# A change to a kernel

A Trainium2 kernel in raw Bass. Each change is traced through the code before it is run; then its result is given, and at the end why.

## The inputs

From the reference program:

~~~python
kernel_name = 'mk_perceiver_d1_seqx_r8_75bda9'
~~~

The reference program's inputs, by name, type and shape:

~~~text
x: float32 [16, 64, 128]
ctx_1024: float32 [16, 1601, 128]
L0_xattn_ln1_g: float32 [128]
L0_xattn_ln1_b: float32 [128]
L0_xattn_ln2_g: float32 [128]
L0_xattn_ln2_b: float32 [128]
L0_xattn_Wq: float32 [128, 1024]
L0_xattn_Wkv: float32 [128, 2048]
L0_xattn_Wo: float32 [1024, 128]
L0_attn_Wq: float32 [256, 128]
L0_attn_Wk: float32 [256, 128]
L0_attn_Wv: float32 [256, 128]
L0_attn_Wo: float32 [128, 256]
L0_attn_lq1: float32 [16, 8]
L0_attn_lk1: float32 [16, 8]
L0_attn_lq2: float32 [16, 8]
L0_attn_lk2: float32 [16, 8]
L0_attn_rms_scale: float32 [16]
L0_ffn_gate_w: float32 [8, 128]
L0_ffn_gate_b: float32 [8]
L0_ffn_expert_w: float32 [8, 128, 128]
L0_ffn_expert_b: float32 [8, 128]
~~~

## The kernel

This version passes the check below. Parts that the changes do not touch are left out, as marked.

~~~python
import concourse.bass as bass
from concourse import mybir
from contextlib import ExitStack
F32 = mybir.dt.float32
F16 = mybir.dt.float16
BF16 = mybir.dt.bfloat16
ALU = mybir.AluOpType
ACT = mybir.ActivationFunctionType
AX = mybir.AxisListType
B, NQ, D = 16, 64, 128
NCTX = 1601
H, DH = 16, 64
COLS = H * NQ
FULL = NCTX // 128
REST = NCTX - FULL * 128
TILES = FULL + 1
UNITS = TILES
LAT = TILES - 1
KEPT = REST - 1
LEFT = FULL * 128 + KEPT
assert KEPT + NQ == 128
HALF = COLS // 2
# ... lines 23 to 33 left out
        self.off = off
    def plus(self, d):
        return Turn(self.off + d)
# ... lines 37 to 39 left out
    def __init__(self, sem, per=1, start=0):
        self.sem, self.per, self.start = sem, per, start
    def upto(self, turn, k=0):
        return turn.plus(-self.start).times(self.per, k + 1)
MAXIMA = 32
# ... lines 45 to 47 left out
for _k in range(8):
    M_ORDER += LONG[2 * _k + 6:2 * _k + 8] + SHORT[_k:_k + 1]
M_ORDER += LONG[22:24]
assert sorted(M_ORDER) == sorted(LONG + SHORT)
# ... lines 52 to 70 stand in the diff
        order += early + ([("ol", 0), ("ol", 1)] if u == LATENTS_AT else []) + late
    return {item: n % 2 for n, item in enumerate(order)}
BANK = bank_of_items()
assert BANK[("ol", 0)] != BANK[("ol", 1)]
# ... lines 75 to 80 left out
PREP = ("q", "m", "mt")
OWN = ("lf", "lt")
assert BANK[("pj", 0)] == 0
def rows_of(t):
    return 128 if t < FULL else REST
def perceiver(nc, x, ctx_in, ln1_g, ln1_b, ln2_g, ln2_b, Wq, Wkv, Wo, aWq, aWk, aWv, aWo,
              lq1, lk1, lq2, lk2, rms_scale, gate_w, gate_b, expert_w, expert_b, out):
    es = ExitStack()
    with es:
        def sb(name, shape, dt=F32):
            return es.enter_context(nc.sbuf_tensor(name, shape, dt))
        def sem(name, per=1, start=0):
            return Signal(es.enter_context(nc.semaphore(name)), per, start)
# ... lines 94 to 100 stand in the diff
        region = sb("region", [128, 10 * 1024])
        def part(start, size, dt=F32):
            v = region[:, start:start + size]
# ... lines 104 to 110 left out
        q_hi = [part(2048 * p, 1024, F16) for p in range(2)]
        q_lo = [part(2048 * p + 1024, 1024, F16) for p in range(2)]
        p_hi = [part(4096 + 1024 * k, 512, F16) for k in range(NPB)]
        p_lo = [part(4608 + 1024 * k, 512, F16) for k in range(NPB)]
        o_sb = part(8192, 2048).rearrange("p (k n) -> p k n", k=2)
        E = [part(2048 * p, 2048).rearrange("p (g c k n) -> p g c k n", g=4, c=2, k=2) for p in range(2)]
        ET = [part(4096 + 2048 * p, 2048).rearrange("p (r h n) -> p r h n", r=4, h=4) for p in range(2)]
        prod = [part(8192 + 1024 * p, 1024).rearrange("p (e o) -> p e o", o=D) for p in range(2)]
# ... lines 119 to 121 left out
        G_hi = sb("G_hi", [128, H, 256], F16)
        G_lo = sb("G_lo", [128, H, 256], F16)
        WO_hi = sb("WO_hi", [128, H, 256], F16)
        WO_lo = sb("WO_lo", [128, H, 256], F16)
# ... lines 126 to 131 left out
        lx = sb("lx", [128, TB, D])
        lk = [sb(f"lk{k}", [128, TB, D], F16) for k in range(2)]
        lk_even = [sb(f"lk_even{k}", [128, TB, D], F16) for k in range(2)]
        lT_hi = sb("lT_hi", [128, B * NQ], F16)
        lT_lo = sb("lT_lo", [128, B * NQ], F16)
        cT_hi = [sb(f"cT_hi{p}", [128, NQ], F16) for p in range(2)]
        cT_lo = [sb(f"cT_lo{p}", [128, NQ], F16) for p in range(2)]
        ck_hi = [sb(f"ck_hi{p}", [128, D], F16) for p in range(2)]
        ck_lo = [sb(f"ck_lo{p}", [128, D], F16) for p in range(2)]
        raw = [sb(f"raw{p}", [128, TILES, D]) for p in range(2)]
        xk = [sb(f"xk{p}", [128, 2, TILES, D], F16) for p in range(2)]
        xk_hi, xk_lo = ([xk[p][:, k] for p in range(2)] for k in range(2))
        xT = [sb(f"xT{p}", [128, 2, TILES * 128], F16) for p in range(2)]
# ... lines 145 to 154 stand in the diff
        sm = sb("sm", [128, 8, 16])
        stc = sb("stc", [128, TILES, 6])
        smc = sb("smc", [128, 8, TILES])
        mhalf = sb("mhalf", [128, 16])
        mx = sb("mx", [128, 8, 4])
        m16 = sb("m16", [128, 8], F16)
        xres = raw[0][:, 0:TB, :]
        hn = raw[1][:, 0:TB, :]
        hT = xk[0][:].rearrange("p k t d -> p (k t d)")[:, 0:2 * B * NQ].bitcast(F32)
# ... lines 164 to 177 left out
        mask = sb("mask", [128, NQ], BF16)
# ... lines 179 to 183 left out
        o_hi = sb("o_hi", [128, 2, COLS], F16)
        o_lo = ew[:].rearrange("p e o -> p (e o)").bitcast(F16).rearrange("p (c n) -> p c n", c=2)
        eb = sb("eb", [NE, 128])
        inv_dram = nc.dram_tensor("inv_dram", (2, COLS), F32, kind="Internal").ap()
        S = es.enter_context(nc.psum_tensor("S", [128, 4, 512], F32))
        OA = es.enter_context(nc.psum_tensor("OA", [128, 2, 512], F32))
        WW = es.enter_context(nc.psum_tensor("WW", [128, 2, 512], F32))
        W = [WW[:, k, :] for k in range(2)]
# ... lines 192 to 240 left out
        pv_done = sem("pv_done", UNITS)
        oa_free = sem("oa_free")
        pe_item = {k: sem("pe_" + k, n) for k, n in
# ... lines 244 to 250 stand in the diff
        left_low = sem("left_low")
        left_row_in = sem("left_row_in")
        left_x_in = [sem(f"left_x_in{p}") for p in range(2)]
# ... lines 254 to 263 left out
        o_hi_done = sem("o_hi_done", 2)
        o_split = sem("o_split", 2)
# ... lines 266 to 292 left out
        fold_banks = [W[0][:, 0:256], W[1][:, 0:256], OA[:, 0, 0:256], OA[:, 1, 0:256]]
# ... lines 294 to 327 left out
        def stats_combine(P, n, link, half=0.5, st=st, sm=sm, scale=1.0, eps=EPS):
# ... lines 329 to 336 left out
            return nc.vector.tensor_scalar(c(7), c(6), scale / D, eps, ALU.mult, ALU.add)
# ... lines 338 to 340 left out
        def token_group(t, turn, g):
            if g < 3:
                return t[turn.off % 2][:, 4 * g:4 * g + 4, 1:D]
            return t[turn.off % 2][0:REST, FULL:TILES, 1:D]
# ... lines 345 to 348 left out
        def transposes(sp, turn):
# ... lines 350 to 352 left out
            if turn.off >= 2:
                sp.wait_ge(s_done.sem, s_done.upto(turn.plus(-2), LAT))
# ... lines 355 to 360 left out
        def left_columns(sp, turn):
            p = turn.off % 2
            if turn.off >= 2:
                sp.wait_ge(pv_done.sem, pv_done.upto(turn.plus(-2), LEFT_AT - 1))
            sp.dma_start(left_x[p][0:2, :], xk[p][KEPT:REST, :, FULL, :]).then_inc(left_x_in[p].sem, 16)
            sp.dma_start(left_x[p][2:3, :], xk_hi[p][KEPT:REST, FULL, :]).then_inc(left_x_in[p].sem, 16)
        def left_rows(sp, turn):
            sp.wait_ge(free["lt"].sem, free["lt"].upto(turn))
            if turn.off > 0:
                sp.wait_ge(pv_done.sem, pv_done.upto(turn.plus(-1), LEFT_AT - 1))
            for k, first in enumerate((0, 0, 8)):
                sp.dma_start(left_row[k:k + 1, :].rearrange("o (r n) -> o r n", n=128), left_pT[first:first + 8, :])\
                  .then_inc(left_row_in.sem, 16)
        def inverse_rows(sp, turn):
# ... lines 375 to 379 left out
            sp.wait_ge(inv_row.sem, landed(turn))
            sp.dma_start(rb[:], row.rearrange("(o n) -> o n", o=1).to_broadcast([128, COLS])).then_inc(rb_in.sem, 16)
        def denominators(eng, vec, turn):
# ... lines 383 to 388 stand in the diff
                eng.wait_ge(rb_in.sem, landed(turn))
                vec.tensor_tensor(o_sb[:, 0, cols], o_sb[:, 0, cols], rb[:, cols], ALU.mult)
                vec.tensor_tensor(o_sb[:, 1, cols], o_sb[:, 1, cols], rb[:, cols], ALU.mult)\
                  .then_inc(o_normed.sem, 1)
        def outputs_low(eng, vec, turn):
            for k in range(2):
                cols = slice(k * HALF, (k + 1) * HALF)
                eng.wait_ge(o_hi_done.sem, o_hi_done.upto(turn, k))
                vec.tensor_tensor(o_lo[:, :, cols], o_sb[:, :, cols], o_hi[:, :, cols], ALU.subtract)\
                  .then_inc(o_split.sem, 1)
# ... lines 399 to 416 left out
        xb = attnT[:].rearrange("p (t d) -> p t d", d=D)
# ... lines 418 to 423 left out
        ex_mm, ex_bias, ex_xb, ex_scaled, ex_summed, ex_even, ex_odd, ex_out = (
            sem("ex_" + n) for n in ("mm", "bias", "xb", "scaled", "summed", "even", "odd", "out"))
# ... lines 426 to 429 left out
        LAST = Turn(B - 1)
        LAST_OUT = {("pj", 0): OA[:, 1, :]}
# ... lines 432 to 473 left out
        def early_columns_out(act):
            wait(act, "ht", Turn(0))
            act.wait_ge(pv_done.sem, pv_done.upto(LAST.plus(-1), TILES - 1))
# ... lines 477 to 539 left out
        def small_weights_tensor(pe, g):
# ... lines 541 to 553 left out
            if g == 2:
                pe.wait_ge(free["q"].sem, free["q"].upto(Turn(0), 3))
# ... lines 556 to 573 left out
        def wait(eng, name, turn):
            eng.wait_ge(ta[name].sem, ta[name].upto(turn))
# ... lines 576 to 597 left out
        def tail_vector(dve, link):
# ... lines 599 to 657 left out
            def gating(g):
# ... lines 659 to 668 left out
                def first_choice():
                    largest(L(0), L(1), L(2), 0, 1)
                    nc.vector.tensor_tensor(L(8), L(0), bc(G1(0), NE), ALU.subtract).then_inc(ta["gexp_in"].sem, 1)
# ... lines 672 to 682 left out
            def weigh_experts(t, half):
# ... lines 684 to 690 left out
                if half == 1:
                    dve.wait_ge(ex_bias.sem, t + 1)
                    nc.vector.tensor_tensor(xb[:, t, :], W[t % 2][:, 0:128], xb[:, t, :], ALU.add).then_inc(ex_odd.sem, 1)
            def add_bias(t):
                dve.wait_ge(ex_bias.sem, t + 1)
                nc.vector.tensor_tensor(xb[:, t, :], W[t % 2][:, 0:128], xres[:, t, :], ALU.add).then_inc(ex_xb.sem, 1)
# ... lines 697 to 770 left out
        def queries(act, t, src):
            wait(act, "projqk", t)
            nc.scalar.copy(Qs[t.off % 2][:].rearrange("p c n -> p (c n)"), src).then_inc(ta["q"].sem, 1)
        def values(act, t, src):
# ... lines 775 to 778 left out
                wait(act, "pv", t.plus(-2))
            v = src.rearrange("p (j h d) -> p j h d", j=2, h=SH)
            for a in range(2):
# ... lines 782 to 788 stand in the diff
                nc.scalar.activation(e, e, ACT.Exp, scale=SD ** -0.5).then_inc(ta["exp"].sem, 1)
            def weights(t, r):
                act.wait_ge(ta["et"].sem, ta["et"].upto(t, r))
                if t.off >= 2 and r == 0:
                    wait(act, "pv", t.plus(-2))
                nc.scalar.copy(ET[t.off % 2][:, r].rearrange("p h n -> p (h n)"), OA[:, r % 2, :])\
                  .then_inc(ta["et_out"].sem, 1)
            def side_copies(n):
                wait(act, "side0", side(n))
                if n <= TB:
                    ins = nc.scalar.copy(OcT[:].rearrange("p c n -> p (c n)"), OA[:, 0, 0:256])
                if n == H_SIDE:
                    ins = nc.scalar.copy(hT[:, 128 * EARLY:128 * TB], OA[:, 0, 384:512])
                if h2_tiles(n):
                    t, w = h2_tiles(n)[0], 128 * len(h2_tiles(n))
                    ins = nc.scalar.copy(hT[:, 128 * t:128 * t + w], OA[:, 0, 256:256 + w])
# ... lines 805 to 809 left out
            def gate_columns(g):
                wait(act, "gates_t", Turn(g))
                for bank, at, t, n in gate_places(g):
                    ins = nc.scalar.copy(gT[:, 128 * t:128 * (t + n)], W[bank][0:NE, at:at + 128 * n])
                ins.then_inc(ta["gt"].sem, 1)
            def scale_experts(t):
# ... lines 816 to 818 left out
                for e in range(NE):
                    ins = nc.scalar.activation(prod[t // 2 % 2][:, e, :],
                                               expert_banks(t)[e // 4][:, D * (e % 4):D * (e % 4) + D],
                                               ACT.Copy, scale=lg[:, 7, t, e:e + 1])
# ... lines 823 to 829 stand in the diff
                if m > 1:
                    side_copies(m - 1)
                if m - 1 == PJ_SIDE:
                    projected(LAST)
                if m + 2 < TB:
                    queries(act, t.plus(2), W[0][:, 0:256])
                if 0 < m < TB - 1:
                    values(act, t.plus(1), W[1])
# ... lines 838 to 845 left out
                if m == 1:
                    for k in range(2):
                        outputs_high(LAST, k)
# ... lines 849 to 867 left out
        def project_values(t, dst):
            for j in range(2):
                cols = hT[:, 128 * t.off + 64 * j:128 * t.off + 64 * j + 64]
                for a in range(2):
                    ins = nc.tensor.matmul(dst[64 * a:64 * a + 64, 256 * j:256 * j + 256], cols, wvaT[:],
# ... lines 873 to 880 left out
        def tail_tensor(pe, side_item, weigh):
            mm = nc.tensor.matmul
# ... lines 883 to 937 left out
            def side_products(n):
                wait(pe, "side0_out", side(n))
                if n == PJ_SIDE:
                    pe.wait_ge(free["pj"].sem, free["pj"].upto(LAST))
# ... lines 942 to 984 left out
            pe.wait_ge(lo_done.sem, lo_done.upto(LAST, LAT - 1))
            self_scores(Turn(0), 0)
            pe.wait_ge(lo_done.sem, lo_done.upto(LAST, LAT))
# ... lines 988 to 991 left out
            for m in range(TB):
# ... lines 993 to 1001 left out
                if m == 0:
                    pe.wait_ge(oa_free.sem, oa_free.upto(LAST))
                    pe.wait_ge(free["ol"].sem, free["ol"].upto(LAST, 1))
# ... lines 1005 to 1046 left out
        def _(sp):
# ... lines 1048 to 1067 left out
            sp.dma_start(gbias[:], gate_b.rearrange("(o e) -> o e", o=1).to_broadcast([128, NE])).then_inc(ld_a.sem, 16)
# ... lines 1069 to 1073 left out
            for k in range(2):
                sp.dma_start(lk_even[k][NQ:128], lk[k][0:NQ]).then_inc(ld_lk.sem, 16)
# ... lines 1076 to 1087 left out
            sp.wait_ge(free["pj"].sem, free["pj"].upto(LAST))
# ... lines 1089 to 1095 left out
        def _(dve):
            chain = [0]
            def link(ins):
                chain[0] += 1
                ins.then_inc(dve_link.sem, 1)
                dve.wait_ge(dve_link.sem, chain[0])
# ... lines 1102 to 1119 left out
            def split_high(turn, g):
# ... lines 1121 to 1124 left out
                if g == 0 and turn.off > 0:
                    dve.wait_ge(normed.sem, normed.upto(turn))
                    if turn.off >= 2:
                        dve.wait_ge(pv_done.sem, pv_done.upto(turn.plus(-2), TILES - 1))
                nc.vector.tensor_copy(token_group(xk_hi, turn, g), token_group(raw, turn, g)).then_inc(split_hi.sem, 1)
            nc.vector.memset(ones[:], 1.0).then_inc(warm.sem, 1)
            nc.vector.memset(st[:], 0.0)
# ... lines 1132 to 1138 stand in the diff
            for k in range(2):
                ins = nc.vector.tensor_scalar(fold[:, k, :], ident[:], gb[:, 2 * k:2 * k + 1], None, ALU.mult)
            link(ins)
# ... lines 1142 to 1155 left out
            for t in range(TB):
                ins = nc.vector.tensor_scalar(lx[:, t, :], lx[:, t, :], sm[:, 0, t:t + 1], sm[:, 1, t:t + 1],
                                              ALU.subtract, ALU.mult)
# ... lines 1159 to 1171 left out
            def amax_map(k):
                dve.wait_ge(ev_w.sem, FOLDS + 8 * k + 8)
                g = G[:, 8 * k:8 * k + 8]
                link(nc.vector.tensor_tensor(g[:, :, 128:129], g[:, :, 128:129], g[:, :, 0:1], ALU.subtract))
# ... lines 1176 to 1184 left out
            nc.vector.tensor_tensor(lT_lo[:, 0:128], lat_out(0), lT_hi[:, 0:128], ALU.subtract).then_inc(lat_lo.sem, 1)
# ... lines 1186 to 1196 left out
            nc.vector.tensor_tensor(lT_lo[:, 128:B * NQ], S[:, 0:2, :].rearrange("p a n -> p (a n)")[:, 128:B * NQ],
                                    lT_hi[:, 128:B * NQ], ALU.subtract).then_inc(lat_lo.sem, 1)
            for k in range(2):
                dve.wait_ge(g_hi_rdy.sem, k + 1)
                nc.vector.scalar_tensor_tensor(chunk(G_lo, k), chunk(G, k), sigma[:, 1:2], chunk(G_hi, k),
                                               ALU.mult, ALU.subtract).then_inc(g_rdy.sem, 1)
# ... lines 1203 to 1212 left out
            def first_maxima(n):
                r, k = MAX_ROWS[n]
                width = 2 * 512 if k == 0 else 512 + REST + NQ
# ... lines 1216 to 1218 left out
            def queries_low(turn, c):
                dve.wait_ge(q_hi_done.sem, q_hi_done.upto(turn, c))
                cols = slice(c * HALF, (c + 1) * HALF)
                p = turn.off % 2
                nc.vector.tensor_tensor(q_lo[p][:, cols], W[BANK[("q", c)]], q_hi[p][:, cols], ALU.subtract)\
                  .then_inc(free["q"].sem, 1)
            def maxima(turn, n):
# ... lines 1226 to 1229 left out
                width = 512 if c < 3 else REST + NQ
                nc.vector.tensor_reduce(mx[:, r, c:c + 1], W[BANK[("m", n)]][:, 0:width], AX.X, ALU.max)\
                  .then_inc(free["m"].sem, 1)
                if n == MAXIMA - 1:
                    dve.wait_ge(free["m"].sem, free["m"].upto(turn, n))
                    dve.wait_ge(pe_item["mt"].sem, pe_item["mt"].upto(turn.plus(-1), 1))
                    nc.vector.tensor_reduce(m16[:], mx[:], AX.X, ALU.max, negate=True).then_inc(m16_done.sem, 1)
            def low_part(turn, u):
# ... lines 1238 to 1240 left out
                nc.vector.tensor_tensor(p_lo[k], src, p_hi[k], ALU.subtract).then_inc(lo_done.sem, 1)
            def left_scores(turn):
                dve.wait_ge(pe_item["lf"].sem, pe_item["lf"].upto(turn))
                parts = W[BANK[("lf", 0)]][:, 0:32].rearrange("p (r c) -> p r c", c=4)[:, :, 0:3]
                nc.vector.tensor_reduce(left_s[:], parts, AX.X, ALU.add).then_inc(free["lf"].sem, 1)
            def left_low_part(turn):
                dve.wait_ge(left_exp.sem, left_exp.upto(turn))
                nc.vector.tensor_tensor(left_p[:, 8:16], left_e[:], left_p[:, 0:8], ALU.subtract)\
                  .then_inc(left_low.sem, 1)
            def slot(b, prep=True, post=True, stats=True):
                nxt = b.plus(1)
                for u in range(UNITS):
# ... lines 1253 to 1264 stand in the diff
                        reciprocals(dve, b.plus(-1))
                    low_part(b, u)
                    if b.off == 0 and u == 4:
# ... lines 1268 to 1270 left out
                    if b is LAST:
                        early_variances(dve, link, u)
                    if b is LAST and u == H_AT - 2:
                        normalise_tiles(dve, range(0, 4))
                    if b is LAST and u == H_AT - 1:
                        normalise_tiles(dve, range(4, EARLY)).then_inc(ta["h"].sem, 1)
                    if b is LAST and u == TILE0_AT:
                        keys(dve, Turn(0), W[0][:, 256:512])
                    if b is LAST and u == KEYS1_AT:
                        keys(dve, Turn(1), W[0][:, 256:512])
                    if prep and u < 2:
                        split_high(nxt, 2 * u)
                        split_high(nxt, 2 * u + 1)
            queries_low(Turn(0), 0)
            first_maxima(0)
            statistics_next(6, TILES)
            queries_low(Turn(0), 1)
# ... lines 1288 to 1294 left out
            queries_low(Turn(0), 2)
# ... lines 1296 to 1298 left out
            queries_low(Turn(0), 3)
# ... lines 1300 to 1304 left out
            nc.vector.tensor_reduce(m16[:], mx[:], AX.X, ALU.max, negate=True).then_inc(m16_done.sem, 1)
            small_weights_vector(dve, 0)
            small_weights_vector(dve, 1)
            slot(Turn(0), post=False)
# ... lines 1309 to 1312 left out
            slot(LAST, prep=False, stats=False)
            tail_vector(dve, link)
        @block.gpsimd
        def _(pool):
# ... lines 1317 to 1328 left out
            nc.gpsimd.tensor_copy(ident16[:], ident[:]).then_inc(consts.sem, 1)
# ... lines 1330 to 1334 left out
            for j in range(2):
                pool.wait_ge(consts.sem, 2 + j)
                nc.gpsimd.affine_select(out=mask[64 * j:64 * j + 64, :], in_=mask[64 * j:64 * j + 64, :],
                                        compare_op=ALU.is_ge, fill=-3e38, base=0,
                                        pattern=[[-1, NQ]], channel_multiplier=1).then_inc(consts.sem, 1)
# ... lines 1340 to 1352 left out
                  .then_inc(rstd_ctx.sem, 1)
            def split_tokens(turn):
                for g in range(GROUPS):
# ... lines 1356 to 1361 stand in the diff
                return (lk if turn.off % 2 else lk_even)[k][NQ:128, turn.off // 2, :]
            def current_T(turn):
                p = turn.off % 2
                if turn.off >= 2:
                    pool.wait_ge(s_done.sem, s_done.upto(turn.plus(-2), LAT))
                nc.gpsimd.tensor_copy(cT_hi[p][:], at64(lT_hi, turn))
                nc.gpsimd.tensor_copy(cT_lo[p][:], at64(lT_lo, turn)).then_inc(curT.sem, 1)
            def current_k(turn):
                p = turn.off % 2
                if turn.off >= 2:
                    pool.wait_ge(pv_done.sem, pv_done.upto(turn.plus(-2), LAT))
# ... lines 1373 to 1375 left out
                nc.gpsimd.tensor_copy(ck_hi[p][NQ:128], at_batch(0, turn))
                nc.gpsimd.tensor_copy(ck_lo[p][NQ:128], at_batch(1, turn)).then_inc(curk.sem, 1)
                pool.wait_ge(curk.sem, curk.upto(turn))
            def slot(b, prep=True, post=True, stats=True):
                if prep:
                    current_T(b.plus(1))
                    split_tokens(b.plus(1))
                    if b.off == 0:
                        current_k(b)
# ... lines 1385 to 1390 stand in the diff
                    inverse_deviation(pool, 1)
                if post:
                    normalise_outputs(pool, nc.gpsimd, b.plus(-1))
# ... lines 1394 to 1406 left out
            for k in range(2, 4):
                pool.wait_ge(g_hi_rdy.sem, k + 1)
                nc.gpsimd.tensor_tensor(chunk(G_lo, k), chunk(G, k), chunk(G_hi, k), ALU.subtract)\
# ... lines 1410 to 1426 left out
            for g in range(WO_GROUPS):
# ... lines 1428 to 1430 left out
                nc.gpsimd.tensor_tensor(wo_slice(WO_lo, g), wo32[g % 4], wo_slice(WO_hi, g), ALU.subtract)\
                  .then_inc(wo_lo_done.sem, 1)
            pool.wait_ge(lk_hi_done.sem, 1)
            nc.gpsimd.tensor_tensor(lk[1][:], lx[:], lk[0][:], ALU.subtract).then_inc(lk_done.sem, 1)
            pool.wait_ge(lk_done.sem, 1)
            slot(Turn(0), post=False)
# ... lines 1437 to 1443 left out
        def _(act):
            act.dma_start(wq_sb, Wq).then_inc(ld_wq.sem, 16)
            act.dma_start(wkv_sb[:, 0:H * DH], Wkv[:, 0:H * DH]).then_inc(ld_wk.sem, 16)
            def evict(n):
                act.wait_ge(pe_w.sem, n + 1)
                if n < FOLDS:
                    hp, kind = n // 2, n % 2
                    dst = (wqT[:, hp, :], wkT[:, hp, :])[kind]
                    ins = nc.scalar.copy(dst, fold_bank(n)[:, 128:256] if kind == 0 else fold_bank(n))
# ... lines 1453 to 1465 left out
            def evict_values(k):
                act.wait_ge(v_folded.sem, k + 1)
                nc.scalar.copy(wvT[:, 2 * k:2 * k + 2].rearrange("p n c -> p (n c)"), OA[:, k % 2, :])\
                  .then_inc(v_evicted.sem, 1)
            def latents_high(k):
                act.wait_ge(lat_t.sem, k + 1)
                cols = slice(0, 128) if k == 0 else slice(128, B * NQ)
                src = lat_out(0) if k == 0 else S[:, 0:2, :].rearrange("p a n -> p (a n)")[:, cols]
                nc.scalar.copy(lT_hi[:, cols], src).then_inc(lat_hi.sem, 1)
            def map_scaled(k):
                nc.scalar.activation(chunk(G, k), chunk(G, k), ACT.Copy, scale=sigma[:, 1:2]).then_inc(g_scaled.sem, 1)
            def map_high(k):
                if k < 2:
                    ins = nc.scalar.activation(chunk(G_hi, k), chunk(G, k), ACT.Copy, scale=sigma[:, 1:2])
                else:
                    act.wait_ge(g_scaled.sem, k - 1)
                    ins = nc.scalar.copy(chunk(G_hi, k), chunk(G, k))
                ins.then_inc(g_hi_rdy.sem, 1)
            def output_map_out(g):
# ... lines 1485 to 1494 left out
                nc.scalar.copy(wo_slice(WO_hi, g), wo32[g % 4]).then_inc(wo_hi_done.sem, 1)
            def outputs_high(turn, k):
                act.wait_ge(o_normed.sem, o_normed.upto(turn, k))
                cols = slice(k * HALF, (k + 1) * HALF)
                nc.scalar.copy(o_hi[:, :, cols], o_sb[:, :, cols]).then_inc(o_hi_done.sem, 1)
            def queries_high(turn, c):
# ... lines 1501 to 1506 stand in the diff
                  .then_inc(free["mt"].sem, 1)
            def exponentials_high(turn, u):
                k = pbuf(turn, u)
                act.wait_ge(s_done.sem, s_done.upto(turn, u))
                if not (turn.off == 0 and u < NPB):
                    act.wait_ge(pv_done.sem, pv_done.upto(turn, u - NPB))
# ... lines 1513 to 1517 left out
            def left_exponentials(turn):
                act.wait_ge(free["lf"].sem, free["lf"].upto(turn))
                nc.scalar.activation(left_p[:, 0:8], left_s[:], ACT.Exp, scale=sigma[:, 0:1])
                nc.scalar.activation(left_e[:], left_s[:], ACT.Exp, scale=sigma[:, 0:1]).then_inc(left_exp.sem, 1)
            def left_turned(turn):
                act.wait_ge(pe_item["lt"].sem, pe_item["lt"].upto(turn))
                if turn.off > 0:
                    act.wait_ge(left_row_in.sem, turn.times(48))
# ... lines 1526 to 1550 stand in the diff
                    early, late = PLAN[u]
                    if b.off == 0 and u == 3:
                        act.wait_ge(wo_lo_done.sem, WO_GROUPS)
                    if b.off == 0 and u == 6:
# ... lines 1555 to 1574 stand in the diff
                        queries(act, Turn(0), W[0][:, 0:256])
                        values(act, Turn(0), W[1])
                    if b is LAST and u == KEYS1_AT:
                        queries(act, Turn(1), W[0][:, 0:256])
                    if b is LAST and u == VALUES1_AT:
                        values(act, Turn(1), W[1])
# ... lines 1581 to 1606 left out
            nc.scalar.copy(lk[0][:], lx[:]).then_inc(lk_hi_done.sem, 1)
            for k in range(2):
                shift_row(Turn(0), k)
            slot(Turn(0), post=False)
            for b in range(1, B - 3):
                slot(Turn(b))
# ... lines 1613 to 1619 stand in the diff
            pe.wait_ge(warm.sem, 1)
            for _ in range(WARM):
                mm(S[:, 3, :], ones[:], ones[:].unsqueeze(1).to_broadcast([128, 4, 128]), start=True, stop=True)
            pe.wait_ge(ld_gb.sem, 64)
# ... lines 1624 to 1628 left out
            for n in range(FOLDS):
                hp, kind = n // 2, n % 2
# ... lines 1631 to 1634 left out
                w = (wq_sb, wkv_sb)[kind][:, 128 * hp:128 * hp + 128]
                mm(fold_bank(n), w, fold[:].rearrange("p k d -> p (k d)"), start=True, stop=True)\
# ... lines 1637 to 1642 left out
            for n in range(FOLDS, FOLDS + H):
                h = n - FOLDS
                pe.wait_ge(ev_w.sem, max(n - 3, FOLDS))
                r = slice(64 * (h % 2), 64 * (h % 2) + 64)
                mm(fold_bank(n), wqT[r, h // 2, :], wkT[r, h // 2, :], start=True, stop=True).then_inc(pe_w.sem, 1)
            def fold_values(k):
# ... lines 1649 to 1652 left out
                for j in range(2):
                    at = H * DH + 128 * (2 * k + j)
                    ins = mm(OA[:, k % 2, 256 * j:256 * j + 256], wkv_sb[:, at:at + 128],
# ... lines 1656 to 1674 left out
            def first_maxima(n):
# ... lines 1676 to 1688 left out
                else:
                    if r == 0:
                        pe.wait_ge(xt_second.sem, landed(Turn(0)))
                    mm(bank[:, 0, :], rows, xT_hi[0][:, 1024:1536], start=True, stop=True)
                    mm(bank[:, 1, 0:REST], rows, xT_hi[0][:, 1536:1536 + REST], start=True, stop=True)
                    ins = mm(bank[:, 1, REST:REST + NQ], q_hi[0][:, COLS + 128 * r:COLS + 128 * r + 128], cT_hi[0][:],
# ... lines 1695 to 1697 left out
            def bank_free(item, turn):
                if turn is LAST and item in LAST_OUT:
                    return
                bank = BANK[item]
                if bank in last_user:
                    (kind, k), t = last_user[bank]
                    pe.wait_ge(free[kind].sem, free[kind].upto(t, k))
                last_user[bank] = (item, turn)
            def side_item(item, turn):
                kind, k = item
                w, p = side_out(item, turn), turn.off % 2
                bank_free(item, turn)
                if kind == "q":
                    if k == 0:
                        pe.wait_ge(curT.sem, curT.upto(turn))
                    for j in range(8):
                        h, c, dst = 8 * (k % 2) + j, 128 * (k // 2), w[:, 64 * j:64 * j + 64]
                        mm(dst, G_hi[:, h, c:c + 128], cT_hi[p][:], start=True, stop=False)
                        mm(dst, G_hi[:, h, c:c + 128], cT_lo[p][:], start=False, stop=False)
                        ins = mm(dst, G_lo[:, h, c:c + 128], cT_hi[p][:], start=False, stop=True)
                if kind == "m":
# ... lines 1719 to 1725 left out
                    rows = q_hi[p][:, 128 * r:128 * r + 128]
                    if c < 3:
                        ins = mm(w, rows, xT_hi[p][:, 512 * c:512 * c + 512], start=True, stop=True)
                    else:
                        mm(w[:, 0:REST], rows, xT_hi[p][:, 1536:1536 + REST], start=True, stop=True)
                        ins = mm(w[:, REST:REST + NQ], q_hi[p][:, COLS + 128 * r:COLS + 128 * r + 128], cT_hi[p][:],
                                 start=True, stop=True)
                if kind == "lf":
                    for r in range(8):
                        rows = slice(128 * r, 128 * r + 128)
                        mm(w[:, 4 * r:4 * r + 2], q_hi[p][:, rows], xT[p][:, :, LEFT], start=True, stop=True)
                        ins = mm(w[:, 4 * r + 2:4 * r + 3], q_lo[p][:, rows], xT_hi[p][:, LEFT:LEFT + 1],
                                 start=True, stop=True)
                if kind == "lt":
# ... lines 1740 to 1751 stand in the diff
                        h, c = n // 2, n % 2
                        whi, wlo = (t_[:, h, 128 * c:128 * c + 128] for t_ in (WO_hi, WO_lo))
                        ohi, olo = (t_[:, c, 64 * h:64 * h + 64] for t_ in (o_hi, o_lo))
                        mm(w[:, 0:NQ], whi, ohi, start=n == 0, stop=False)
                        mm(w[:, 0:NQ], whi, olo, start=False, stop=False)
                        ins = mm(w[:, 0:NQ], wlo, ohi, start=False, stop=n == 2 * H - 1)
                ins.then_inc(pe_item[kind].sem, 1)
            def scores(turn, u):
                p = turn.off % 2
                if not (turn.off == 0 and u < 2):
# ... lines 1762 to 1768 stand in the diff
                    at = slice(128 * u, 128 * u + 128)
                    keys_of = [(slice(0, 128), xT_hi[p][:, at], xT_lo[p][:, at], 0)]
                else:
                    at = slice(128 * u, 128 * u + KEPT)
                    keys_of = [(slice(0, KEPT), xT_hi[p][:, at], xT_lo[p][:, at], 0),
                               (slice(KEPT, 128), cT_hi[p][:], cT_lo[p][:], COLS)]
                def cols(first, k):
                    return slice(first + HALF * k, first + HALF * k + HALF)
                for k in range(2):
                    for r, hi, lo, qc in keys_of:
                        mm(banks[r, k, :], hi, q_hi[p][:, cols(qc, k)], start=True, stop=False)
                for k in range(2):
                    for r, hi, lo, qc in keys_of:
# ... lines 1782 to 1788 stand in the diff
                ins.then_inc(s_done.sem, 1)
            def weigh(turn, u):
                p, kb = turn.off % 2, pbuf(turn, u)
                pe.wait_ge(lo_done.sem, lo_done.upto(turn, u))
                if u == 0 and turn.off > 0:
                    pe.wait_ge(oa_free.sem, oa_free.upto(turn.plus(-1)))
                first, last = u == 0, u == LAT
                outs = [OA[:, k, :] for k in range(2)]
                if u < LAT:
                    parts = [(slice(0, 128), xk_hi[p][:, u, :], xk_lo[p][:, u, :], outs, first, last)]
                else:
                    pe.wait_ge(curk.sem, curk.upto(turn))
                    for k in range(2):
                        bank_free(("ol", k), turn)
                    tok, own = slice(0, KEPT), slice(KEPT, 128)
                    parts = [(tok, xk_hi[p][tok, u, :], xk_lo[p][tok, u, :], outs, first, last),
                             (own, ck_hi[p][own], ck_lo[p][own], [W[BANK[("ol", k)]] for k in range(2)], True, True)]
                ph, pl = p_hi[kb], p_lo[kb]
                cols = [slice(HALF * k, HALF * k + HALF) for k in range(2)]
                for k in range(2):
                    for r, hi, lo, dst, first, last in parts:
                        mm(dst[k], hi, ph[r, cols[k]], start=first, stop=False)
                for k in range(2):
                    for r, hi, lo, dst, first, last in parts:
                        mm(dst[k], hi, pl[r, cols[k]], start=False, stop=False)
                for k in range(2):
                    for r, hi, lo, dst, first, last in parts:
                        ins = mm(dst[k], lo, ph[r, cols[k]], start=False, stop=last)
                ins.then_inc(pv_done.sem, 1)
            def weigh_left(turn):
                pe.wait_ge(left_x_in[turn.off % 2].sem, raw_loaded(turn))
                pe.wait_ge(left_row_in.sem, turn.times(48, 48))
                for k in range(2):
                    mm(OA[:, k, :], left_x[turn.off % 2][:], left_row[:, HALF * k:HALF * k + HALF],
                       start=False, stop=False)
            def slot(b, prep=True, post=True):
                nxt, old = b.plus(1), b.plus(-1)
                def side_items(items):
                    for item in items:
                        if item[0] in OWN:
                            side_item(item, b)
# ... lines 1830 to 1853 stand in the diff
                        pe.wait_ge(free["lf"].sem, free["lf"].upto(LAST))
                        early_x1(pe)
                    if b is LAST and u == H_AT:
                        pe.wait_ge(free["lt"].sem, free["lt"].upto(LAST))
                        early_columns(pe)
                    if b is LAST and u == TILE0_AT:
                        wait(pe, "hcopy", Turn(0))
                        project(Turn(0), W[0])
                        project_values(Turn(0), W[1])
                    if b is LAST and u == KEYS1_AT:
                        wait(pe, "kx", Turn(0))
                        project(Turn(1), W[0])
                    if b is LAST and u == VALUES1_AT:
                        wait(pe, "vb", Turn(0))
                        project_values(Turn(1), W[1])
            for k in range(2):
                pe.wait_ge(g_rdy.sem, k + 1)
                side_item(("q", k), Turn(0))
# ... lines 1872 to 1877 left out
            side_item(("q", 2), Turn(0))
# ... lines 1879 to 1883 left out
            side_item(("q", 3), Turn(0))
# ... lines 1885 to 1896 left out
            for k in range(2):
                side_item(("mt", k), Turn(0))
            pe.wait_ge(wt_c.sem, 3)
            slot(Turn(0), post=False)
# ... lines 1901 to 1919 left out
        args.append(nc.dram_tensor(name, a.shape, mybir.dt.from_np(a.dtype), kind="ExternalInput").ap())
# ... lines 1921 to 1923 left out
~~~

## The check

Each version is built for the chip and then run in the instruction-level simulator with its race detector on. The run must end, and the outputs must be finite and agree with the reference within bounds. A version can fail by a data race, a semaphore race, a deadlock, NaN or inf, wrong values, a read of memory that it has not written, or a refusal by the build. The simulator fills memory that was never written with NaN and refuses most reads of bytes that still belong to an earlier tile.

## Change 1, to the kernel above

~~~diff
--- before.py
+++ after.py
@@ -52,19 +52,19 @@
 def some(first, count):
     return [("m", n) for n in range(first, first + count)]
 PLAN = [([], []),
-        ([], []),
-        ([], [("lf", 0)]),
+        ([], [("pj", 0)]),
+        ([("lf", 0)], []),
         ([("q", 0), ("q", 1)], some(0, 2)),
         (some(2, 2), some(4, 2)),
-        ([("q", 2), ("q", 3)], some(6, 1) + [("lt", 0)]),
+        ([("lt", 0), ("q", 2), ("q", 3)], some(6, 1)),
         (some(7, 2), some(9, 2)),
         (some(11, 2), some(13, 2)),
         (some(15, 2), some(17, 2)),
         (some(19, 2), some(21, 2)),
         (some(23, 2), some(25, 2)),
         (some(27, 2), some(29, 3)),
-        ([("mt", 0), ("mt", 1)], [("pj", 0)])]
-LATENTS_AT = 1
+        ([("mt", 0), ("mt", 1)], [])]
+LATENTS_AT = 0
 def bank_of_items():
     order = []
     for u, (early, late) in enumerate(PLAN):
@@ -94,7 +94,7 @@
         ident = sb("ident", [128, 128])
         ident16 = sb("ident16", [128, 128], F16)
         ones = sb("ones", [128, 128])
-        ones16 = sb("ones16", [1, 64], F16)
+        first_row = sb("first_row", [128, NQ], F16)
         rcol = sb("rcol", [128, 8])
         rinv = sb("rinv", [128, 8])
         rb = sb("rb", [128, COLS])
@@ -145,10 +145,11 @@
         xT_hi, xT_lo = ([xT[p][:, k] for p in range(2)] for k in range(2))
         left_s = sb("left_s", [128, 8])
         left_e = sb("left_e", [128, 8])
-        left_p = sb("left_p", [128, 16], F16)
+        left_p = sb("left_p", [128, 128], F16)
         left_pT = sb("left_pT", [16, 128], F16)
-        left_row = sb("left_row", [3, COLS], F16)
-        left_x = [sb(f"left_x{p}", [3, D], F16) for p in range(2)]
+        left_row = sb("left_row", [128, COLS], F16)
+        left_x = [sb(f"left_x{p}", [128, D], F16) for p in range(2)]
+        q32 = [sb(f"q32_{k}", [128, HALF]) for k in range(2)]
         srow = sb("srow", [1, COLS])
         attnT = sb("attnT", [128, B * NQ])
         st = sb("st", [128, 16, 6])
@@ -244,7 +245,8 @@
                    (("q", 4), ("mt", 2), ("pj", 1), ("lf", 1), ("lt", 1))}
         pe_item["m"] = sem("pe_m", MAXIMA, 1)
         q_hi_done = sem("q_hi_done", 4)
-        free = {"q": sem("q_lo_done", 4), "m": sem("m_reduced", MAXIMA, 1),
+        q_low = sem("q_low", 4, 1)
+        free = {"q": sem("q_copied", 4), "m": sem("m_reduced", MAXIMA, 1),
                 "mt": sem("m_row", 2), "ol": sem("ol_copied", 2), "pj": sem("pj_copied", 1),
                 "lf": sem("left_summed"), "lt": sem("left_turned")}
         left_exp = sem("left_exp")
@@ -383,6 +385,12 @@
             eng.wait_ge(oa_free.sem, oa_free.upto(turn))
             eng.wait_ge(free["ol"].sem, free["ol"].upto(turn, 1))
             vec.tensor_tensor(srow[:], o_sb[0:1, 0, :], o_sb[0:1, 1, :], ALU.add).then_inc(srow_done.sem, 1)
+        def latent_outputs(eng, copy, turn):
+            eng.wait_ge(pv_done.sem, pv_done.upto(turn, LAT))
+            if turn.off > 0:
+                eng.wait_ge(o_split.sem, o_split.upto(turn.plus(-1), 1))
+            for k in range(2):
+                copy(o_sb[:, 1, k * HALF:(k + 1) * HALF], W[BANK[("ol", k)]]).then_inc(free["ol"].sem, 1)
         def normalise_outputs(eng, vec, turn):
             for k in range(2):
                 cols = slice(k * HALF, (k + 1) * HALF)
@@ -782,7 +790,7 @@
                 r = slice(64 * a, 64 * a + 64)
                 ins = nc.scalar.copy(Vb[t.off % 2][r, :, :, a, 0:2 * SD], v[r])
             ins.then_inc(ta["vb"].sem, 1)
-        def tail_scalar(act, outputs, latent_outputs, outputs_high, projected):
+        def tail_scalar(act, outputs, outputs_high, projected):
             def exp(t, k):
                 act.wait_ge(ta["shifted"].sem, ta["shifted"].upto(t, k))
                 e = E[t.off % 2][:, 2 * k:2 * k + 2].rearrange("p g c k n -> p (g c k n)")
@@ -823,7 +831,7 @@
                 ins.then_inc(ex_scaled.sem, 1)
             exp(Turn(0), 0)
             outputs(LAST)
-            latent_outputs(LAST)
+            latent_outputs(act, nc.scalar.copy, LAST)
             exp(Turn(0), 1)
             for m in range(TB):
                 t = Turn(m)
@@ -1132,7 +1140,12 @@
             nc.vector.memset(stc[:], 0.0)
             nc.vector.memset(mx[:].rearrange("p r c -> p (r c)"), -3e38)
             dve.wait_ge(warm.sem, 1)
-            link(nc.vector.memset(ones16[:], 1.0))
+            nc.vector.memset(left_row[:], 0.0)
+            nc.vector.memset(left_p[:], 0.0)
+            for p in range(2):
+                nc.vector.memset(left_x[p][:], 0.0)
+            link(nc.vector.memset(first_row[:], 0.0))
+            link(nc.vector.memset(first_row[0:1, :], 1.0))
             dve.wait_ge(gains_t.sem, 1)
             link(nc.vector.tensor_copy(gb[:], OA[:, 0, 0:4]))
             dve.wait_ge(consts.sem, 2)
@@ -1253,12 +1266,12 @@
                     if stats:
                         statistics(b.plus(2), u)
                     for kind, k in PLAN[u][0] + PLAN[u][1]:
-                        if kind == "q" and prep:
-                            queries_low(nxt, k)
                         if kind == "m" and prep:
                             maxima(nxt, k)
                         if kind == "lf":
                             left_scores(b)
+                    if u == LATENTS_AT and post:
+                        latent_outputs(dve, nc.vector.tensor_copy, b.plus(-1))
                     if u == LEFT_LOW_AT:
                         left_low_part(b)
                     if u == RECIPROCALS_AT and post:
@@ -1356,6 +1369,12 @@
                     lo, hi, f = token_group(xk_lo, turn, g), token_group(xk_hi, turn, g), token_group(raw, turn, g)
                     pool.wait_ge(split_hi.sem, split_hi.upto(turn, g))
                     nc.gpsimd.tensor_tensor(lo, f, hi, ALU.subtract).then_inc(split.sem, 1)
+            def queries_low_part(turn, c):
+                pool.wait_ge(free["q"].sem, free["q"].upto(turn, c))
+                cols = slice(c * HALF, (c + 1) * HALF)
+                p = turn.off % 2
+                nc.gpsimd.tensor_tensor(q_lo[p][:, cols], q32[c % 2][:], q_hi[p][:, cols], ALU.subtract)\
+                  .then_inc(q_low.sem, 1)
             def at64(t, turn):
                 return t[:, 64 * turn.off:64 * turn.off + 64]
             def at_batch(k, turn):
@@ -1385,6 +1404,9 @@
                     current_k(b.plus(1))
                 if post:
                     denominators(pool, nc.gpsimd, b.plus(-1))
+                if prep:
+                    for c in range(4):
+                        queries_low_part(b.plus(1), c)
                 if stats:
                     inverse_deviation_ctx(b.plus(2))
                 if b is LAST:
@@ -1501,6 +1523,10 @@
                 act.wait_ge(pe_item["q"].sem, pe_item["q"].upto(turn, c))
                 p = turn.off % 2
                 nc.scalar.copy(q_hi[p][:, c * HALF:(c + 1) * HALF], W[BANK[("q", c)]]).then_inc(q_hi_done.sem, 1)
+                if turn.off > 0:
+                    if turn.off > 1 or c > 1:
+                        act.wait_ge(q_low.sem, q_low.upto(turn, c - 2))
+                    nc.scalar.copy(q32[c % 2][:], W[BANK[("q", c)]]).then_inc(free["q"].sem, 1)
             def shift_row(turn, k):
                 act.wait_ge(pe_item["mt"].sem, pe_item["mt"].upto(turn, k))
                 nc.scalar.copy(q_hi[turn.off % 2][0:1, k * HALF:(k + 1) * HALF], W[BANK[("mt", k)]][0:1, :])\
@@ -1526,25 +1552,22 @@
                 nc.scalar.copy(left_pT[:], W[BANK[("lt", 0)]][0:16, 0:128]).then_inc(free["lt"].sem, 1)
             def outputs(turn):
                 act.wait_ge(pv_done.sem, pv_done.upto(turn, LAT))
+                if turn.off > 0:
+                    act.wait_ge(o_split.sem, o_split.upto(turn.plus(-1), 1))
                 nc.scalar.copy(o_sb[:, 0, :], OA[:].rearrange("p a n -> p (a n)")).then_inc(oa_free.sem, 1)
-            def latent_outputs(turn):
-                act.wait_ge(pv_done.sem, pv_done.upto(turn, LAT))
-                for k in range(2):
-                    nc.scalar.copy(o_sb[:, 1, k * HALF:(k + 1) * HALF], W[BANK[("ol", k)]])\
-                      .then_inc(free["ol"].sem, 1)
             def projected(turn):
                 act.wait_ge(pe_item["pj"].sem, pe_item["pj"].upto(turn))
                 dst = attnT[:, 64 * turn.off:64 * turn.off + 64]
                 nc.scalar.activation(dst, side_out(("pj", 0), turn)[:, 0:NQ], ACT.Copy, scale=wscale[:, 1:2])\
                   .then_inc(free["pj"].sem, 1)
-            def side_item(item, nxt, old, prep, post):
+            def side_item(item, nxt, old, prep):
                 kind, k = item
                 if kind == "q" and prep:
                     queries_high(nxt, k)
                 if kind == "mt" and prep:
                     shift_row(nxt, k)
-                if kind == "pj" and post:
-                    projected(old)
+                if kind == "pj" and old.off > 0:
+                    projected(old.plus(-1))
             def slot(b, prep=True, post=True, stats=True):
                 nxt, old = b.plus(1), b.plus(-1)
                 for u in range(UNITS):
@@ -1555,20 +1578,21 @@
                         lambdas_scalar(act)
                     exponentials_high(b, u)
                     for item in early:
-                        side_item(item, nxt, old, prep, post)
+                        if item[0] == "lt":
+                            left_turned(b)
+                        else:
+                            side_item(item, nxt, old, prep)
                     if u == LEFT_EXP_AT:
                         left_exponentials(b)
                     exponentials_full(b, u)
                     if u == 0 and post:
                         outputs(old)
-                    if u == LATENTS_AT and post:
-                        latent_outputs(old)
                     if u in OUTPUTS_HIGH_AT and post:
                         outputs_high(old, OUTPUTS_HIGH_AT[u])
                     for item in late:
-                        side_item(item, nxt, old, prep, post)
-                        if item[0] == "lt":
-                            left_turned(b)
+                        side_item(item, nxt, old, prep)
+                    if b is LAST and u == LAT:
+                        projected(old)
                     if b is LAST and u == H_AT:
                         early_columns_out(act)
                     if b is LAST and u == TILE0_AT:
@@ -1613,7 +1637,7 @@
             slot(Turn(B - 3))
             slot(Turn(B - 2), stats=False)
             slot(LAST, prep=False, stats=False)
-            tail_scalar(act, outputs, latent_outputs, outputs_high, projected)
+            tail_scalar(act, outputs, outputs_high, projected)
         @block.tensor
         def _(pe):
             mm = nc.tensor.matmul
@@ -1740,12 +1764,12 @@
                     pe.wait_ge(left_low.sem, left_low.upto(turn))
                     if turn is LAST:
                         pe.wait_ge(x1_read.sem, 1)
-                    ins = mm(w[0:16, 0:128], left_p[:], ident16[:], start=True, stop=True)
+                    ins = mm(w[:, 0:128], left_p[:], ident16[:], start=True, stop=True)
                 if kind == "mt":
                     pe.wait_ge(m16_done.sem, m16_done.upto(turn))
                     for j in range(4):
-                        ins = mm(w[0:1, 128 * j:128 * j + 128], m16[:, 4 * k + j:4 * k + j + 1], ident16[:],
-                                 start=True, stop=True)
+                        ins = mm(w[:, 128 * j:128 * j + 128], m16[:, 4 * k + j:4 * k + j + 1].to_broadcast([128, 128]),
+                                 ident16[:], start=True, stop=True)
                 if kind == "pj":
                     pe.wait_ge(o_split.sem, o_split.upto(turn, 1))
                     for n in range(2 * H):
@@ -1762,7 +1786,10 @@
                     pe.wait_ge(lo_done.sem, lo_done.upto(turn, u - 2))
                 if u == 0:
                     pe.wait_ge(free["mt"].sem, free["mt"].upto(turn, 1))
-                    pe.wait_ge(free["q"].sem, free["q"].upto(turn, 3))
+                    if turn.off == 0:
+                        pe.wait_ge(free["q"].sem, free["q"].upto(turn, 3))
+                    else:
+                        pe.wait_ge(q_low.sem, q_low.upto(turn, 3))
                     pe.wait_ge(xt_low.sem, landed(turn))
                 banks = score_banks(turn, u)
                 if u < LAT:
@@ -1782,7 +1809,7 @@
                         mm(banks[r, k, :], hi, q_lo[p][:, cols(qc, k)], start=False, stop=False)
                 if u == LAT:
                     for k in range(2):
-                        mm(banks[KEPT:128, k, :], ones16[:], q_hi[p][0:1, cols(0, k)], start=False, stop=False)
+                        mm(banks[KEPT:128, k, :], first_row[:], q_hi[p][:, cols(0, k)], start=False, stop=False)
                 for k in range(2):
                     for r, hi, lo, qc in keys_of:
                         ins = mm(banks[r, k, :], lo, q_hi[p][:, cols(qc, k)], start=False, stop=True)
@@ -1830,24 +1857,23 @@
                         elif item[0] in PREP:
                             if prep:
                                 side_item(item, nxt)
-                        elif post:
-                            side_item(item, old)
+                        elif old.off > 0:
+                            side_item(item, old.plus(-1))
                 for u in range(UNITS):
-                    if post and u == LATENTS_AT:
-                        weigh(old, LAT)
                     scores(b, u)
                     side_items(PLAN[u][0])
                     if b is LAST and u == LAT:
                         wait(pe, "kx", Turn(1))
-                        side_items(PLAN[u][1])
+                        side_item(("pj", 0), old)
                     if u >= 2:
                         weigh(b, u - 2)
-                    elif post and u == 0:
-                        weigh(old, LAT - 1)
+                    if u == LATENTS_AT and post:
+                        weigh(old, LAT)
                     if u == LEFT_AT:
                         weigh_left(b)
-                    if not (b is LAST and u == LAT):
-                        side_items(PLAN[u][1])
+                    if u == LAT and b is not LAST:
+                        weigh(b, LAT - 1)
+                    side_items(PLAN[u][1])
                     if b is LAST and u == X1_AT:
                         pe.wait_ge(free["pj"].sem, free["pj"].upto(Turn(2 * EARLY - 1)))
                         pe.wait_ge(free["ol"].sem, free["ol"].upto(LAST.plus(-1), 1))
~~~

### Trace

1. The diff, hunk by hunk.
- PLAN: "pj" moves from u=12 late to u=1 late, "lf" and "lt" move from late to early, LATENTS_AT goes 1 → 0. This touches BANK.
- `ones16` is replaced by `first_row` [128,64] F16. `left_p`, `left_row` and `left_x` grow to 128 wide or tall. `q32` is new, 2×[128,512] F32.
- New semaphore `q_low` (per 4, start 1). `free["q"]` is now also incremented by ScalarE.
- `latent_outputs` is shared, has an `o_split` wait, and runs on DVE in the slots and ScalarE in the tail.
- DVE memsets cover `first_row`, `left_p`, `left_row` and `left_x`. `queries_low` leaves the DVE slot.
- Pool gains `queries_low_part`. ScalarE copies W to `q32`. `outputs` waits on `o_split`. `projected` lags one more turn.
- PE: "lt" and "mt" write 128 partitions, `scores` waits on `q_low`, the shift matmul uses `first_row`, and the `weigh` calls move.

2. BANK by hand. The order is early + ol + late.
- ol0=0, ol1=1, pj is n=2 (bank 0, assert holds), lf is n=3 (bank 1).
- u3: q0 bank 0, q1 bank 1, m0 bank 0, m1 bank 1. u4 holds n=8..11.
- u5: lt n=12 (bank 0), q2 n=13 (bank 1), q3 n=14 (bank 0), m6 n=15.
- Total: 2+1+1+4+4+4+6×4+1+2 = 43, counting u6..u10 at 4 each and u11 at 5, so u11 ends at n=40. mt0 is n=41 (bank 1) and mt1 is n=42 (bank 0).
- Both printed asserts hold. q0/q1 and q2/q3 remain on different banks.

3. Do the `weigh` calls keep `pv_done` in order? In slot b, u=0 issues `weigh(old, 12)`. u=2..12 issue `weigh(b, 0..10)`, and u=12 adds `weigh(b, 11)` unless b is LAST. That gives 13 increments per turn in order 0..12. For LAST, the tail supplies 11 and 12 in left-out lines, as before. `weigh(b,11)` waits on `lo_done.upto(b,11)`, which needs `scores(b,11)`, already issued. No cycle arises there.

4. `q_low` counts. `upto(turn,k)` = (off−1)·4+k+1.
- Turn 1, c=2 waits for 1, and c=3 waits for 2.
- Turn 2, c=0 gives k=−2, so 4−1 = 3, which is turn 1's c=2, the last reader of `q32[0]`. c=1 gives 4, the last reader of `q32[1]`.
- `scores(turn,0)` waits for 4·off, all four low parts.
The reuse of `q32` is therefore covered. ScalarE writes `q32` before Pool reads it, ordered by `free["q"]`.

5. `free["q"]` increments. Turn 0's four come from DVE `queries_low` and later ones from ScalarE. ScalarE's first (value 5) follows PE's q0 of turn 1 in slot 0. That in turn follows `pe.wait_ge(free["q"].sem, free["q"].upto(turn, 3))` = 4 in `scores(Turn(0),0)`. The two producers are ordered, so each wait value has one meaning.

6. Does Pool's read of `q_hi` have an order? Pool waits only on `free["q"]`, attached to the second ScalarE copy. The `q_hi` write is the earlier copy on the same queue, which increments `q_hi_done`. The Trainium skill page "PSUM — Partial Sum Buffer" states that the ScalarE queue is strict FIFO and that engine-attached increments fire on completion. It does not state that an earlier instruction has completed by then. This stays a small doubt.

7. A second ScalarE writer of `q_hi`. `shift_row` does `nc.scalar.copy(q_hi[turn.off % 2][0:1, k * HALF:(k + 1) * HALF], W[BANK[("mt", k)]][0:1, :])`. For k=0,1 these are the columns of c=0,1, partition 0. The new Pool instruction reads `q_hi[p][:, cols]` over all 128 partitions. Is Pool's read for c=0,1 ordered before this write? In `queries_high(nxt, 2)` and `(nxt, 3)` at u=5, ScalarE itself waits `q_low.upto(turn, 0)` and `q_low.upto(turn, 1)`. `shift_row(nxt,k)` comes at u=12 on the same engine. Those two waits close it.

8. Pool position and deadlock. `queries_low_part` follows `denominators(old)`, which needs `oa_free(old)` from ScalarE at u=0 and `free["ol"]` from DVE at u=0.
- It precedes `normalise_outputs(old)`, so `o_normed` now comes only after q3's copy at ScalarE u=5.
- If `outputs_high(old,·)` stood on ScalarE before u=5, ScalarE would block before those copies, which is a cycle. `OUTPUTS_HIGH_AT` is left out. `RECIPROCALS_AT` and the position of DVE's `outputs_low` are left out too.
- ScalarE's u=5 wait on `q_low` needs Pool's c=0, which needs only ScalarE's u=3 copy and the earlier Pool work.
The printed lines show no cycle.

9. Free counts for "pj". The item in slot b is now for turn b−2, issued for b≥2, so turns 0..13 go at u=1. `side_item(("pj",0), old)` at LAST u=12 gives turn 14, and ScalarE mirrors this with `projected(old)`. The order is kept, one increment each.
- In slots 0 and 1 the item is skipped and `last_user` follows the issued order.
- At LAST u=12, bank 0 is reused after `wait(pe,"kx",Turn(1))`. ScalarE's `queries` read of `W[0][:, 0:256]` for turn 1 is governed by left-out constants, at the same point as before.
- `pe.wait_ge(free["pj"].sem, free["pj"].upto(Turn(2 * EARLY - 1)))` at X1_AT in LAST needs 2·EARLY−1 ≤ 13. Before the change turns up to 13 were also complete by then, since turn 14 came at u=12. The count is unchanged.

10. `o_sb`, `o_hi` and `o_lo` reuse.
- `outputs(turn)` and `latent_outputs` wait `o_split.upto(turn-1,1)` before overwriting `o_sb`. That covers DVE's read, and ScalarE's through `o_hi_done`.
- `o_hi` of turn t−1 is read by PE's pj at slot t+1, u=1. It is overwritten by `outputs_high(t)` in slot t+1. ScalarE runs `projected(t−1)` at u=1 late, waiting on `pe_item["pj"]`, before any `outputs_high` at u≥2.
- `o_lo` is rewritten after `o_hi_done`, so it inherits that order.
- In the tail, `projected(14)` precedes `outputs_high(LAST,·)`.

11. "ol" banks at u=0. `bank_free` waits on mt1 (bank 0) and mt0 (bank 1), the last users. DVE reads both banks after `pv_done`, and PE's next writers, pj and lf, wait on `free["ol"]`. The `own` matmul writes all 128 output partitions, so the copy reads written data. The two DVE copies finish in queue order on one semaphore.

12. New operands.
- `first_row` has row 0 set to one and the rest zero, linked, so the product selects `q_hi` row 0. K goes from 1 to 128 and M is 64. The output slice `banks[KEPT:128]` starts at 64 (REST=65, KEPT=64).
- The zero memsets precede two `link` waits on DVE.
- The later DMA writes to `left_row` and `left_x` come many waits downstream. Rows 3..127 stay zero, so `weigh_left` adds the same sum.
- The broadcast `m16` stationary operand has step 0. The Trainium skill does not say whether that is refused.

13. Space. Added per partition: `q32` 4096 B and `left_p` 224 B. The others already reserved their bytes on all partitions. The total cannot be formed because allocations are left out.

14. Weighing. No printed line gives a certain fault. The riskiest new access is Pool's read of `q_hi` against `shift_row`, closed by `act.wait_ge(q_low.sem, q_low.upto(turn, c - 2))`. Open doubts remain in the completion order of step 6, the left-out positions of step 8, the broadcast operand and the space. The forecast is a pass.

Verdict before the run: it passes the check (chance of passing: 57 in 100).

### Result

The version passed the check. It also gave the right result on a Trainium2 chip.

## Why change 1 passed

A near version failed with a data race:

~~~text
RaceCondition: Single-core race (core 0)
WRITE(region) without proper synchronization with prior op READ(region) which is Pool instruction #117, but this WRITE is only synchronized with Pool instructions through #116.
Prior Instruction I-3464 :  PL TensorTensor wait:S[o_hi_done]>=1 out=[dt.float16@ew_set:[[2048, 128], [1024, 2], [1, 512]]] in=[dt.float32@region_set+8192:[[10240, 128], [1024, 2], [1, 512]], dt.float16@o_hi_set:[[2048, 128], [1024, 2], [1, 512]]] op=AluOpType.subtract  update:S[o_split]++1
[cut]
~~~

From that version to this one:

~~~diff
--- before.py
+++ after.py
@@ -388,4 +388,6 @@
         def latent_outputs(eng, copy, turn):
             eng.wait_ge(pv_done.sem, pv_done.upto(turn, LAT))
+            if turn.off > 0:
+                eng.wait_ge(o_split.sem, o_split.upto(turn.plus(-1), 1))
             for k in range(2):
                 copy(o_sb[:, 1, k * HALF:(k + 1) * HALF], W[BANK[("ol", k)]]).then_inc(free["ol"].sem, 1)
@@ -1551,4 +1553,6 @@
             def outputs(turn):
                 act.wait_ge(pv_done.sem, pv_done.upto(turn, LAT))
+                if turn.off > 0:
+                    act.wait_ge(o_split.sem, o_split.upto(turn.plus(-1), 1))
                 nc.scalar.copy(o_sb[:, 0, :], OA[:].rearrange("p a n -> p (a n)")).then_inc(oa_free.sem, 1)
             def projected(turn):
~~~

The weak spot is `o_sb = part(8192, 2048)`, reused every turn. Turn t's `outputs` and `latent_outputs` overwrite it, and `outputs_low` of turn t−1 must have finished reading it. The rule comes from the message: a write needs a semaphore path from the earlier read on another engine.

Before the change that path came through "pj". PE waited `o_split.upto(turn, 1)` at u=12, and ScalarE's `projected(old)` waited on that item before the next slot's `outputs` and `latent_outputs`. The change moves "pj" for turn b−2 to u=1 of slot b, behind the u=0 copies of turn b−1. It also moves `latent_outputs` to DVE, so the old path is gone.

The two added waits, `o_split.upto(turn.plus(-1), 1)`, replace it. For turn 1 the value is 2, which covers both halves of turn 0.

The near version lacks both waits. I-3464 is `outputs_low` for turn 0, k=0, on Pool: it waits `o_hi_done>=1`, reads `region_set+8192` and `o_hi`, writes `ew` (`o_lo`) and increments `o_split`. The message is cut before the writer. It is likely ScalarE's `outputs` of turn 1, whose earlier `o_normed` waits would order it only through #116. DVE's `latent_outputs` is the other candidate. On a chip (not run), `o_lo` could be computed from the next turn's unnormalised values.

The trace in hindsight. Step 10 decided it by quoting the `o_split` wait, but it named the wrong reader. "That covers DVE's read" (step 10) and "DVE's `outputs_low`" (step 8) are false: I-3464 shows that instruction on Pool. Step 14 ranked the `q_hi` read riskiest, while the near run points to the `o_sb` overwrite.

The counts hold: 43 items, `q_low` values 3 and 4, 4096 B and 224 B.

Steps 3, 8 and 9 rested on left-out lines, and "at u≥2" in step 10 guessed `OUTPUTS_HIGH_AT`.

The result settles the deadlock, space and broadcast-operand doubts. The detector accepted step 6's order, but one correct chip run does not prove it for every timing.

To carry over. When a pipeline stage is moved to a later slot or another engine, list the buffer reuses that its waits ordered only transitively. Check that each overwrite still has a semaphore path from the previous turn's last reader.
